# A change to a kernel

A Trainium2 kernel in Tile for eight cores. Each change is traced through the code before it is run; then its result is given, and at the end why.

## The inputs

From the reference program:

~~~python
kernel_name = 'mk_conv_seq_d1_conv_nhwc768_a81cee'
_drawn_inputs = setup_float32
def setup_float32(seed: int = 0):
    np.random.seed(seed)
    _w = jnp.asarray
    def _rec_inputs():
        import jax
        import jax.numpy as jnp
        _gk = jax.random.key(0)
        x = -4.65e-05 + 0.9999 * jax.random.normal(jax.random.fold_in(_gk, 1), (4, 128, 128, 768), jnp.float32)
        return x
    x = _rec_inputs()
    def _L0_conv_setup():
        import jax, jax.numpy as jnp
        import numpy as np
        B, H, W, C = (4, 128, 128, 768)
        NUM_BLOCKS = 8
        BLOCK = C // NUM_BLOCKS
        HSF = 1
        SCALE = 0.02
        LAMBD = 0.01
        HARD_FRAC = 1.0
        def softshrink(v, lambd):
            return jnp.where(v > lambd, v - lambd, jnp.where(v < -lambd, v + lambd, 0.0))
        key = jax.random.key(0)
        ks = jax.random.split(key, 5)
        return {'x': jax.random.normal(ks[0], (B, H, W, C), dtype=jnp.float32), 'w1': SCALE * jax.random.normal(ks[1], (2, NUM_BLOCKS, BLOCK, BLOCK * HSF), dtype=jnp.float32), 'b1': SCALE * jax.random.normal(ks[2], (2, NUM_BLOCKS, BLOCK * HSF), dtype=jnp.float32), 'w2': SCALE * jax.random.normal(ks[3], (2, NUM_BLOCKS, BLOCK * HSF, BLOCK), dtype=jnp.float32), 'b2': SCALE * jax.random.normal(ks[4], (2, NUM_BLOCKS, BLOCK), dtype=jnp.float32)}
    _L0_conv_all = _L0_conv_setup()
    _L0_conv_in = {k: v for k, v in _L0_conv_all.items() if k in ('w1', 'b1', 'w2', 'b2', )}
    del _L0_conv_all
    return {
        "x": x,
        "L0_conv_w1": _L0_conv_in["w1"],
        "L0_conv_b1": _L0_conv_in["b1"],
        "L0_conv_w2": _L0_conv_in["w2"],
        "L0_conv_b2": _L0_conv_in["b2"],
    }
def setup_float32(seed=0):
    import zlib
    import numpy as np
    out = dict(_drawn_inputs(seed))
    spreads = {}
    factors = {'L0_conv_b1': 8.0}
    for name, (base, spread) in spreads.items():
        noise = np.random.default_rng([zlib.crc32(name.encode()), seed]).standard_normal(out[name].shape)
        drawn = base * np.exp(spread * noise) if base else spread * noise
        out[name] = jnp.asarray(drawn.astype(out[name].dtype))
    for name, factor in factors.items():
        out[name] = (out[name] * factor).astype(out[name].dtype)
    return out
def setup_inputs():
    return {k: jnp.asarray(v).astype(jnp.bfloat16) for k, v in setup_float32(0).items()}
~~~

## The kernel

This version passes the check below.

~~~python
from contextlib import ExitStack
import ml_dtypes
import numpy as np
from concourse import mybir
from concourse.libnrt import PhysicalAddress, logical_to_physical_core_id
from concourse.kernels.custom_comms.operand import get_peer_info
BF = mybir.dt.bfloat16
F32 = mybir.dt.float32
ALU = mybir.AluOpType
AF = mybir.ActivationFunctionType
NARM = 128
NODE = 128
LAM = 0.01
B, H, W, C, BLK = 4, 128, 128, 768, 96
CH = 4
NCH = H // CH
NB = 6
LAG = 3
KG = 4
def input_shard_spec():
    eight = ("core_a", "core_b", "hbm")
    return {
        "x": (None, None, None, eight),
        "L0_conv_w1": (None, eight, None, None),
        "L0_conv_b1": (None, eight, None),
        "L0_conv_w2": (None, eight, None, None),
        "L0_conv_b2": (None, eight, None),
    }
def _core(arm, r):
    base = arm.logical - arm.logical % 8
    return PhysicalAddress.from_phys(logical_to_physical_core_id((base + r) % NODE, arm.node_id_4, trn_type="TRN2"))
def _mask(arm, r):
    return get_peer_info(_core(arm, r), _core(arm, 0)).peer_dma_mask
def _tables():
    n = np.arange(128)
    s = 1.0 / np.sqrt(128.0)
    k65 = np.arange(65)
    k63 = np.arange(1, 64)
    ang = lambda a, b: 2 * np.pi * np.outer(a, b) / 128.0
    fa = np.concatenate([np.cos(ang(n, k65)), -np.sin(ang(n, k63))], 1) * s
    c63, s63 = np.cos(ang(n, k63)), np.sin(ang(n, k63))
    c0, c64 = np.ones((128, 1)), np.cos(ang(n, np.array([64])))
    fbr = np.concatenate([c63, c0, -s63, c64], 1) * s
    fbi = np.concatenate([s63, c0, c63, -c64], 1) * s
    kh = np.concatenate([k63, [0], 128 - k63, [64]])
    cc = np.cos(ang(kh, n)) * s
    cs = -np.sin(ang(kh, n)) * s
    alpha = np.full(65, 2.0)
    alpha[0] = alpha[64] = 1.0
    wd = np.concatenate([alpha[:, None] * np.cos(ang(k65, n)), -2.0 * np.sin(ang(k63, n))], 0) * s
    return [t.astype(ml_dtypes.bfloat16) for t in (fa, fbr, fbi, cc, cs, wd, np.eye(128))]
class Unit:
    def __init__(self, tc, x, consts, pools, split):
        self.tc, self.nc, self.x = tc, tc.nc, x
        self.k = consts
        self.p = pools
        self.split = split
        self.turn = 0
        self.pend = []
    def load_later(self, b, gate=False):
        nc = self.nc
        xt = self.p["x"][b % len(self.p["x"])]
        if gate:
            nc.scalar.copy(xt[:, 0, 0:1], self.k["zero"][:, 0:1])
        nc.sync.dma_start(out=xt[:], in_=self.x[b].rearrange("h w c -> w h c"))
        return xt
    def warm(self, n):
        pw = self.bank([128, 2, 512], "pw")
        for i in range(n):
            self.nc.tensor.matmul(pw[:, i % 2, :], self.k["zero"][:, 0:128], self.k["zero"][:], start=True, stop=True)
    def fill(self, n):
        pw = self.p["pv"].tile([128, 512], F32, name="pw", tag="pv")
        for i in range(n):
            self.nc.tensor.matmul(pw[:], self.k["zero"][:, 0:128], self.k["zero"][:], start=True, stop=True)
    def bank(self, shape, name):
        return self.p["pb"].tile(shape, F32, name=name, tag="pb")
    def evac(self, i, out, in_, split=False):
        if (self.split or split) and i % 2:
            self.nc.vector.tensor_copy(out, in_)
        else:
            self.nc.scalar.copy(out, in_)
    def banks(self, i, name):
        p = self.p
        if i % 2 == 0:
            return [(p["pb"].tile([128, 8, 128], F32, name=name, tag="pb"), 0, 8, i // 2)]
        return [(p[t].tile([128, 4, 128], F32, name=name, tag=t), 4 * e, 4, e) for e, t in enumerate(("po", "pv"))]
    def fwd(self, g, k0, n, a):
        nc, k, p = self.nc, self.k, self.p
        pb = p["pb"].tile([128, KG, 2, 128], F32, name="pb", tag="pb")
        for j in range(n):
            kw = k0 + j
            nc.tensor.matmul(pb[0:96, j, 0, :], a[:, kw, :], k["fbr"][:], start=True, stop=True)
            im = a[:, 64 + kw, :] if 0 < kw < 64 else k["zero"][:, 0:96]
            nc.tensor.matmul(pb[0:96, j, 1, :], im, k["fbi"][:], start=True, stop=True)
        xg = k["xg"][g % len(k["xg"])]
        xb = p["xb"].tile([96, KG, 2, 128], BF, name="xb")
        nc.scalar.copy(xb[:, 0:n], pb[0:96, 0:n])
        nc.vector.tensor_copy(xg[0:96, 0:n, :, 63:128:64], xb[:, 0:n, :, 63:128:64])
        ins = [xb[:, 0:n, t].rearrange("p n (a s) -> p n a s", a=2)[:, :, :, 0:63] for t in range(2)]
        for half, op in ((0, ALU.add), (64, ALU.subtract)):
            nc.vector.tensor_tensor(xg[0:96, 0:n, :, half:half + 63], ins[0], ins[1], op)
        return xg
    def aside(self):
        if self.pend:
            self.pend.pop(0)()
    def mlp1(self, g, n, xg):
        nc, k, p = self.nc, self.k, self.p
        og = k["og"][g % len(k["og"])]
        for t, (wa, wp, wm) in enumerate((("wr0", "wi1n", "wr1"), ("wr1", "wr0", "wr0n"))):
            po = p["po"].tile([128, KG, 128], F32, name="po", tag="po")
            nc.tensor.matmul(po[0:96, 0:n], k[wa][:], xg[:, 0:n, 0, :], start=True, stop=False)
            nc.tensor.matmul(po[0:96, 0:n, 0:64], k[wp][0:96], xg[0:96, 0:n, 1, 0:64], start=False, stop=False)
            nc.tensor.matmul(po[0:96, 0:n, 64:128], k[wm][0:96], xg[0:96, 0:n, 1, 64:128], start=False, stop=True)
            nc.scalar.activation(og[0:96, t, 0:n], po[0:96, 0:n], AF.Relu)
        return og
    def mlp2(self, n, og, v):
        nc, k, p = self.nc, self.k, self.p
        for j0 in range(0, n, 2):
            m = min(2, n - j0)
            pv = p["pv"].tile([128, 2, 192], F32, name="pv", tag="pv")
            for j in range(m):
                nc.tensor.matmul(pv[:, j], og[:, 0, j0 + j, :], k["m2r"][:], start=True, stop=False)
                nc.tensor.matmul(pv[:, j], og[0:96, 1, j0 + j, :], k["m2i"][0:96], start=False, stop=True)
            self.evac(j0 // 2, v[:, j0:j0 + m].rearrange("p n r c -> p n (r c)"), pv[:, 0:m])
    def shrink(self, k0, n, v):
        nc = self.nc
        s = self.p["s"]
        t = self.p["t"].tile([128, 2 * KG, 2, BLK], BF, name="t")
        lo, hi = max(k0, 1), min(k0 + n, 64)
        ops = [lambda: nc.vector.tensor_scalar(t[:, 0:n], v[:, 0:n], -LAM, LAM, ALU.max, ALU.min)]
        for q in range(2):
            ops.append(lambda q=q: nc.vector.tensor_tensor(s[q][:, k0:k0 + n, :], v[:, 0:n, q], t[:, 0:n, q], ALU.subtract))
        if hi > lo:
            ops += [
                lambda: nc.vector.tensor_copy(s[0][:, 64 + lo:64 + hi, :], s[1][:, lo:hi, :]),
                lambda: nc.vector.tensor_scalar(s[1][:, 64 + lo:64 + hi, :], s[0][:, lo:hi, :], -1.0, None, ALU.mult),
            ]
        self.pend += ops
    def widths(self, j, xt, first):
        a = self.p["s"][0]
        parts = self.banks(j, "pa") if first else [(self.bank([128, 8, 128], "pa"), 0, 8, 0)]
        for pa, d, m, e in parts:
            c0 = 8 * j + d
            for i in range(m):
                self.nc.tensor.matmul(pa[:, i, :], xt[:, :, c0 + i], self.k["fa"][:], start=True, stop=True)
            self.evac(e, a[:, :, c0:c0 + m], pa[:].rearrange("p c s -> p s c"))
        if first and j == 5:
            self.warm(18)
    def modes(self):
        a = self.p["s"][0]
        groups = [(k0, KG) for k0 in range(0, 64, KG)] + [(64, 1)]
        ng = len(groups)
        f, o, v, start = {}, {}, None, 0
        for i in range(ng + 3):
            if 0 <= i - 2 < ng:
                o[i - 2] = self.mlp1(i - 2, groups[i - 2][1], f[i - 2])
            g = i - 3
            if g >= 0:
                k0, n = groups[g]
                if v is None:
                    v, start = self.p["v"].tile([128, 2 * KG, 2, BLK], BF, name="v"), k0
                d = k0 - start
                self.mlp2(n, o[g], v[:, d:d + n])
                if d or g >= ng - 3:
                    self.shrink(start, d + n, v)
                    v = None
            if i < ng:
                f[i] = self.fwd(i, *groups[i], a)
                for _ in range(2 + i % 2):
                    self.aside()
            else:
                while self.pend:
                    self.aside()
            yield i
        self.warm(9)
    def heights(self, j):
        nc, k = self.nc, self.k
        s, z = self.p["s"], self.p["s"][1]
        for pc, d, m, e in self.banks(j, "pc"):
            c0 = 8 * j + d
            for i in range(m):
                nc.tensor.matmul(pc[:, i, :], s[0][:, :, c0 + i], k["cc"][:], start=True, stop=False)
                nc.tensor.matmul(pc[:, i, :], s[1][:, :, c0 + i], k["cs"][:], start=False, stop=True)
            self.evac(e, z[:, :, c0:c0 + m], pc[:].rearrange("p c h -> p h c"))
    def spatial(self, xt, j, last):
        nc, k = self.nc, self.k
        z = self.p["s"][1]
        for pd, d, m, e in self.banks(j if last else 1, "pd"):
            pd = pd[:].rearrange("p (a q) s -> p a (q s)", q=4)[:, :, 0:384]
            h0 = 8 * j + d
            xv = xt[:, h0:h0 + m, :].rearrange("p (a h) c -> p a (h c)", h=4)
            act = e % 2 == 0 if last else j in (6, 13, 15)
            for i in range(m // 4):
                nc.tensor.matmul(pd[:, i], k["wd"][:], z[:, h0 + 4 * i:h0 + 4 * i + 4, :], start=True, stop=not act)
            if act:
                for i in range(m // 4):
                    nc.tensor.matmul(pd[:, i], k["eye"][:], xv[:, i], start=False, stop=True)
                nc.scalar.copy(xv, pd)
            else:
                nc.vector.tensor_tensor(xv, pd, xv, ALU.add)
    def run(self, rows, early):
        xts = self.p["x"]
        for b in range(B):
            done = 0
            def step():
                nonlocal done
                if b and done < H // 8:
                    self.spatial(xts[b - 1], done, False)
                    done += 1
                    rows(b - 1, 8 * done)
            for j in range(BLK // 8):
                self.widths(j, xts[b], b == 0)
                if j:
                    step()
            step()
            step()
            step()
            if b == 0:
                self.k["derive"]()
                self.warm(3)
            for i in self.modes():
                if i < 2:
                    step()
                    if b == 0:
                        self.fill(3)
                if b == 0 and i == 4:
                    early()
            for j in range(BLK // 8):
                self.heights(j)
        for j in range(H // 8):
            self.spatial(xts[B - 1], j, True)
            rows(B - 1, 8 * j + 8)
def _body_562f5b4a6fd3_kernel(tc, ins, outs):
    nc = tc.nc
    x, out = ins["x"], outs[0]
    w1, b1, w2, b2 = (ins["L0_conv_" + s] for s in ("w1", "b1", "w2", "b2"))
    pid = nc.partition_id()
    n_arr = CH * (3 * 16 + 4 * 8)
    with tc.sbuf_pool(name="const", bufs=1) as cp:
        k = {}
        xts = [cp.tile([128, H, BLK], BF, name=f"x{i}") for i in range(B)]
        ss = cp.tile([128, 2, 128, BLK], BF, name="ss")
        k["zero"] = cp.tile([128, 512], BF, name="zero")
        nc.vector.memset(k["zero"][:], 0.0)
        nc.scalar.activation(k["zero"][:, 0:1], k["zero"][:, 0:1], AF.Relu)
        names = ("fa", "fbr", "fbi", "cc", "cs", "wd", "eye")
        drams = [nc.inline_tensor(tab, name="tab_" + name) for name, tab in zip(names, _tables())]
        for name in names:
            k[name] = cp.tile([128, 128], BF, name=name)
        nc.sync.dma_start(out=k["fa"][:], in_=drams[0][:, :])
        for c0 in range(0, BLK, 48):
            nc.sync.dma_start(out=xts[0][:, :, c0:c0 + 48], in_=x[0, :, :, c0:c0 + 48].rearrange("h w c -> w h c"))
        for name, dram in list(zip(names, drams))[1:3]:
            nc.gpsimd.dma_start(out=k[name][:], in_=dram[:, :])
        for name, j in (("wr0", 0), ("wr1", 1)):
            k[name] = cp.tile([97, 96], BF, name=name)
            nc.gpsimd.dma_start(out=k[name][0:96, :], in_=w1[j, 0])
            nc.gpsimd.dma_start(out=k[name][96:97, :], in_=b1[j])
        k["m2r"] = cp.tile([97, 192], BF, name="m2r")
        k["m2i"] = cp.tile([97, 192], BF, name="m2i")
        for j in range(2):
            nc.gpsimd.dma_start(out=k["m2r"][0:96, 96 * j:96 * j + 96], in_=w2[j, 0])
            nc.gpsimd.dma_start(out=k["m2r"][96:97, 96 * j:96 * j + 96], in_=b2[j])
        for name, dram in list(zip(names, drams))[3:]:
            nc.gpsimd.dma_start(out=k[name][:], in_=dram[:, :])
        k["xg"], k["og"] = [], []
        for i in range(3):
            xg = cp.tile([97, KG, 2, 128], BF, name=f"xg{i}")
            nc.vector.memset(xg[96:97], 1.0)
            k["xg"].append(xg)
        for i in range(2):
            og = cp.tile([97, 2, KG, 128], BF, name=f"og{i}")
            nc.vector.memset(og[96:97], 1.0)
            k["og"].append(og)
        for name in ("wi1n", "wr0n"):
            k[name] = cp.tile([97, 96], BF, name=name)
        def derive():
            nc.vector.tensor_scalar(k["wi1n"][0:96, :], k["wr1"][0:96, :], -1.0, None, ALU.mult)
            nc.vector.tensor_scalar(k["wr0n"][0:96, :], k["wr0"][0:96, :], -1.0, None, ALU.mult)
            nc.vector.tensor_scalar(k["m2i"][0:96, 0:96], k["m2r"][0:96, 96:192], -1.0, None, ALU.mult)
            nc.vector.tensor_copy(k["m2i"][0:96, 96:192], k["m2r"][0:96, 0:96])
        k["derive"] = derive
        land = [cp.tile([128, CH, C], BF, name=f"land{i}") for i in range(NB)]
        with tc.collective(replica_groups=[list(range(8))], shared_outs=[l[:] for l in land], sems=2 * NB) as cc:
            arr, cred = cc.sems[:NB], cc.sems[NB:]
            def pools(stack):
                return {
                    "x": xts,
                    "ss": ss,
                    "s": [ss[:, 0], ss[:, 1]],
                    "xb": stack.enter_context(tc.sbuf_pool(name="xb", bufs=2)),
                    "t": stack.enter_context(tc.sbuf_pool(name="t", bufs=1)),
                    "v": stack.enter_context(tc.sbuf_pool(name="v", bufs=2)),
                    "pb": stack.enter_context(tc.psum_pool(name="pb", bufs=2)),
                    "po": stack.enter_context(tc.psum_pool(name="po", bufs=2)),
                    "pv": stack.enter_context(tc.psum_pool(name="pv", bufs=2)),
                }
            with tc.If(pid == 0) as cmp:
                with ExitStack() as st:
                    p = pools(st)
                    u = Unit(tc, x, k, p, True)
                    u.warm(30)
                    cc.wait_entry_barrier(synchronizes=[l[:] for l in land])
                    total = B * NCH
                    nxt = 0
                    def rows(b, h):
                        nonlocal nxt
                        while nxt < (b * H + h) // CH:
                            n, slot = nxt, land[nxt % NB]
                            h0 = (n % NCH) * CH
                            cc.wait_inc(arr[n % NB], n_arr, acquire=[slot[:]], block_collective=True)
                            nc.gpsimd.tensor_copy(slot[:, :, 0:BLK], xts[b][:, h0:h0 + CH, :])
                            nc.sync.dma_start(out=out[b, h0:h0 + CH].rearrange("h w c -> w h c"), in_=slot[:])
                            old = n - LAG
                            if old >= 0 and old + NB < total:
                                cc.remote_sem_update_broadcast(cred[old % NB], release=[land[old % NB][:]])
                                cc.wait_inc(cred[old % NB], 2, block_collective=True)
                            nxt += 1
                    u.run(rows, lambda: [u.load_later(b, b == 1) for b in range(1, B)])
            with cmp.Else():
                with ExitStack() as st:
                    p = pools(st)
                    u = Unit(tc, x, k, p, True)
                    u.warm(30)
                    nxt = 0
                    def rows(b, h):
                        nonlocal nxt
                        while nxt < (b * H + h) // CH:
                            n, h0 = nxt, (nxt % NCH) * CH
                            slot = land[n % NB]
                            if n >= NB:
                                cc.wait_inc(cred[n % NB], 2, acquire=[slot[:]], block_collective=True)
                            for arm in tc.SwitchCoreId([mybir.EngineType.Pool], n=NARM):
                                r = arm.logical % 8
                                if r == 0:
                                    continue
                                pa = _core(arm, 0)
                                for q in range(CH):
                                    cc.remote_dma(slot[:, q, r * BLK:(r + 1) * BLK], xts[b][:, h0 + q, :],
                                                  remote_sem=arr[n % NB], pid=pa.pnc, routing_id=pa.rid,
                                                  dma_engine_mask=_mask(arm, r))
                            nxt += 1
                    u.run(rows, lambda: [u.load_later(b, b == 1) for b in range(1, B)])
def kernel(tc, ins, outs):
    with tc.manual_schedule():
        _body_562f5b4a6fd3_kernel(tc, ins, outs)
~~~

## The check

Each version is built for the chip and then run in the instruction-level simulator with its race detector on. The run must end, and the outputs must be finite and agree with the reference within bounds. A version can fail by a data race, a semaphore race, a deadlock, NaN or inf, wrong values, a read of memory that it has not written, or a refusal by the build. The simulator fills memory that was never written with NaN and refuses most reads of bytes that still belong to an earlier tile. Tile gives a tile its slot at its first write; tiles of one tag take their slots in the order in which the code first writes them, while other ready work may be reordered; a deadlock over slots is found when the kernel is built.

## Change 1, to the kernel above

~~~diff
--- before.py
+++ after.py
@@ -57,6 +57,7 @@
         self.split = split
         self.turn = 0
         self.pend = []
+        self.late = []
     def load_later(self, b, gate=False):
         nc = self.nc
         xt = self.p["x"][b % len(self.p["x"])]
@@ -113,7 +114,7 @@
             nc.tensor.matmul(po[0:96, 0:n, 64:128], k[wm][0:96], xg[0:96, 0:n, 1, 64:128], start=False, stop=True)
             nc.scalar.activation(og[0:96, t, 0:n], po[0:96, 0:n], AF.Relu)
         return og
-    def mlp2(self, n, og, v):
+    def mlp2(self, n, og, v, tail):
         nc, k, p = self.nc, self.k, self.p
         for j0 in range(0, n, 2):
             m = min(2, n - j0)
@@ -121,8 +122,8 @@
             for j in range(m):
                 nc.tensor.matmul(pv[:, j], og[:, 0, j0 + j, :], k["m2r"][:], start=True, stop=False)
                 nc.tensor.matmul(pv[:, j], og[0:96, 1, j0 + j, :], k["m2i"][0:96], start=False, stop=True)
-            self.evac(j0 // 2, v[:, j0:j0 + m].rearrange("p n r c -> p n (r c)"), pv[:, 0:m])
-    def shrink(self, k0, n, v):
+            self.evac(0 if tail else j0 // 2, v[:, j0:j0 + m].rearrange("p n r c -> p n (r c)"), pv[:, 0:m])
+    def shrink(self, k0, n, v, tail):
         nc = self.nc
         s = self.p["s"]
         t = self.p["t"].tile([128, 2 * KG, 2, BLK], BF, name="t")
@@ -130,7 +131,12 @@
         ops = [lambda: nc.vector.tensor_scalar(t[:, 0:n], v[:, 0:n], -LAM, LAM, ALU.max, ALU.min)]
         for q in range(2):
             ops.append(lambda q=q: nc.vector.tensor_tensor(s[q][:, k0:k0 + n, :], v[:, 0:n, q], t[:, 0:n, q], ALU.subtract))
-        if hi > lo:
+        if tail and hi > lo:
+            self.late += [
+                lambda: nc.scalar.copy(s[0][:, 64 + lo:64 + hi, :], s[1][:, lo:hi, :]),
+                lambda: nc.scalar.mul(s[1][:, 64 + lo:64 + hi, :], s[0][:, lo:hi, :], -1.0),
+            ]
+        elif hi > lo:
             ops += [
                 lambda: nc.vector.tensor_copy(s[0][:, 64 + lo:64 + hi, :], s[1][:, lo:hi, :]),
                 lambda: nc.vector.tensor_scalar(s[1][:, 64 + lo:64 + hi, :], s[0][:, lo:hi, :], -1.0, None, ALU.mult),
@@ -144,14 +150,15 @@
             for i in range(m):
                 self.nc.tensor.matmul(pa[:, i, :], xt[:, :, c0 + i], self.k["fa"][:], start=True, stop=True)
             self.evac(e, a[:, :, c0:c0 + m], pa[:].rearrange("p c s -> p s c"))
-        if first and j == 5:
-            self.warm(18)
+        if first and j == 7:
+            self.warm(7)
     def modes(self):
         a = self.p["s"][0]
         groups = [(k0, KG) for k0 in range(0, 64, KG)] + [(64, 1)]
         ng = len(groups)
         f, o, v, start = {}, {}, None, 0
         for i in range(ng + 3):
+            ready, self.late = self.late, []
             if 0 <= i - 2 < ng:
                 o[i - 2] = self.mlp1(i - 2, groups[i - 2][1], f[i - 2])
             g = i - 3
@@ -160,9 +167,9 @@
                 if v is None:
                     v, start = self.p["v"].tile([128, 2 * KG, 2, BLK], BF, name="v"), k0
                 d = k0 - start
-                self.mlp2(n, o[g], v[:, d:d + n])
+                self.mlp2(n, o[g], v[:, d:d + n], g >= ng - 4)
                 if d or g >= ng - 3:
-                    self.shrink(start, d + n, v)
+                    self.shrink(start, d + n, v, g >= ng - 3)
                     v = None
             if i < ng:
                 f[i] = self.fwd(i, *groups[i], a)
@@ -171,7 +178,10 @@
             else:
                 while self.pend:
                     self.aside()
+                for op in ready:
+                    op()
             yield i
+        assert not self.late and not self.pend
         self.warm(9)
     def heights(self, j):
         nc, k = self.nc, self.k
@@ -181,6 +191,7 @@
             for i in range(m):
                 nc.tensor.matmul(pc[:, i, :], s[0][:, :, c0 + i], k["cc"][:], start=True, stop=False)
                 nc.tensor.matmul(pc[:, i, :], s[1][:, :, c0 + i], k["cs"][:], start=False, stop=True)
+            e = {10: 0, 11: 1 - e}.get(j, e)
             self.evac(e, z[:, :, c0:c0 + m], pc[:].rearrange("p c h -> p h c"))
     def spatial(self, xt, j, last):
         nc, k = self.nc, self.k
@@ -223,7 +234,7 @@
                     step()
                     if b == 0:
                         self.fill(3)
-                if b == 0 and i == 4:
+                if b == 0 and i == 0:
                     early()
             for j in range(BLK // 8):
                 self.heights(j)
@@ -248,8 +259,8 @@
         for name in names:
             k[name] = cp.tile([128, 128], BF, name=name)
         nc.sync.dma_start(out=k["fa"][:], in_=drams[0][:, :])
-        for c0 in range(0, BLK, 48):
-            nc.sync.dma_start(out=xts[0][:, :, c0:c0 + 48], in_=x[0, :, :, c0:c0 + 48].rearrange("h w c -> w h c"))
+        for c0, c1 in ((0, 64), (64, BLK)):
+            nc.sync.dma_start(out=xts[0][:, :, c0:c1], in_=x[0, :, :, c0:c1].rearrange("h w c -> w h c"))
         for name, dram in list(zip(names, drams))[1:3]:
             nc.gpsimd.dma_start(out=k[name][:], in_=dram[:, :])
         for name, j in (("wr0", 0), ("wr1", 1)):
@@ -281,7 +292,8 @@
             nc.vector.tensor_copy(k["m2i"][0:96, 96:192], k["m2r"][0:96, 0:96])
         k["derive"] = derive
         land = [cp.tile([128, CH, C], BF, name=f"land{i}") for i in range(NB)]
-        with tc.collective(replica_groups=[list(range(8))], shared_outs=[l[:] for l in land], sems=2 * NB) as cc:
+        pre = cp.tile([128, 8, 16], BF, name="pre")
+        with tc.collective(replica_groups=[list(range(8))], shared_outs=[l[:] for l in land] + [pre[:]], sems=2 * NB) as cc:
             arr, cred = cc.sems[:NB], cc.sems[NB:]
             def pools(stack):
                 return {
@@ -299,8 +311,8 @@
                 with ExitStack() as st:
                     p = pools(st)
                     u = Unit(tc, x, k, p, True)
-                    u.warm(30)
-                    cc.wait_entry_barrier(synchronizes=[l[:] for l in land])
+                    u.warm(41)
+                    cc.wait_entry_barrier(synchronizes=[l[:] for l in land] + [pre[:]])
                     total = B * NCH
                     nxt = 0
                     def rows(b, h):
@@ -308,8 +320,8 @@
                         while nxt < (b * H + h) // CH:
                             n, slot = nxt, land[nxt % NB]
                             h0 = (n % NCH) * CH
-                            cc.wait_inc(arr[n % NB], n_arr, acquire=[slot[:]], block_collective=True)
                             nc.gpsimd.tensor_copy(slot[:, :, 0:BLK], xts[b][:, h0:h0 + CH, :])
+                            cc.wait_inc(arr[n % NB], n_arr if n else n_arr // CH * (CH + 1), acquire=[slot[:, :, BLK:]], block_collective=True)
                             nc.sync.dma_start(out=out[b, h0:h0 + CH].rearrange("h w c -> w h c"), in_=slot[:])
                             old = n - LAG
                             if old >= 0 and old + NB < total:
@@ -321,7 +333,7 @@
                 with ExitStack() as st:
                     p = pools(st)
                     u = Unit(tc, x, k, p, True)
-                    u.warm(30)
+                    u.warm(41)
                     nxt = 0
                     def rows(b, h):
                         nonlocal nxt
@@ -340,7 +352,18 @@
                                                   remote_sem=arr[n % NB], pid=pa.pnc, routing_id=pa.rid,
                                                   dma_engine_mask=_mask(arm, r))
                             nxt += 1
-                    u.run(rows, lambda: [u.load_later(b, b == 1) for b in range(1, B)])
+                    def first():
+                        for b in range(1, B):
+                            u.load_later(b, b == 1)
+                        for arm in tc.SwitchCoreId([mybir.EngineType.Pool], n=NARM):
+                            r = arm.logical % 8
+                            if r == 0:
+                                continue
+                            pa = _core(arm, 0)
+                            cc.remote_dma(pre[:, r, :], xts[0][:, 0, 0:16],
+                                          remote_sem=arr[0], pid=pa.pnc, routing_id=pa.rid,
+                                          dma_engine_mask=_mask(arm, r))
+                    u.run(rows, first)
 def kernel(tc, ins, outs):
     with tc.manual_schedule():
         _body_562f5b4a6fd3_kernel(tc, ins, outs)
~~~

### Trace

1. The hunks, in order.
- `self.late = []`: a new Python list.
- `mlp2(..., tail)`: `evac(0 if tail else j0 // 2, ...)` sends the tail's `pv` tiles to ScalarE.
- `shrink(..., tail)`: the two mirror writes into `s[0]` and `s[1]` at `64+lo:64+hi` go to `self.late`, as `nc.scalar.copy` and `nc.scalar.mul`.
- `widths`: `warm(18)` at j=5 becomes `warm(7)` at j=7, tag `pb`.
- `modes`: swaps `late` into `ready`, runs `ready` after the drain, adds an assert.
- `heights`: `e` is remapped for j=10 and 11.
- `run`: `early()` moves from i=4 to i=0.
- The load of `xts[0]` is split 64/32 rather than 48/48.
- `pre` [128, 8, 16] joins `shared_outs` and the entry barrier.
- `warm(30)` becomes `warm(41)`.
- Core 0's `rows`: the copy precedes `wait_inc`, the count differs for n=0, and the acquire is `slot[:, :, BLK:]`.
- The peers' `first()`: the loads, then one remote DMA into `pre[:, r, :]` on `arr[0]`.

2. Does any late operation run too early, or never? `ng` is 17 and g = i-3. At g=12, d=0 and no shrink runs. At g=13, i=16, `shrink(48, 8, v, False)` runs with its mirrors in `pend`. At g=14, i=17, `shrink(56, 4, v, True)` puts three operations in `pend` and two in `late`. The `else` branch drains `pend`; `ready` was taken before, so it is empty. At i=18, `ready` holds g=14's pair, g=15 puts its own pair in the fresh `late`, `pend` drains, and the first pair runs. At i=19, g=16 has lo=64 and hi=64, so it adds no mirror, and g=15's pair runs. The loop ends there with both lists empty, and the assert holds.

3. Are the values right? For g=14 the copy is `s[0][:, 120:124] <- s[1][:, 56:60]` and the mul is `s[1][:, 120:124] <- -s[0][:, 56:60]`. Both sources were written by the subtracts drained at i=17. The closures capture each call's own `lo` and `hi`. `fwd` reads `a[:, 64 + kw]` up to kw=63 at i=15, and index 64 at i=16, before these overwrites. ScalarE may read and write SBUF in bf16, and the Trainium skill's ScalarE page lists a constant multiply and a plain copy on that engine. VectorE to ScalarE order follows from Tile's dependencies on `ss`. `heights` is emitted after the generator ends, so it reads finished columns.

4. PSUM. Tag `pb` has two slots of [128, 8, 128] fp32, 4 KiB or two banks each; `po` and `pv` have two one-bank slots each: 4+2+2 = 8 banks. `warm(7)` alternates the halves of one `pb` tile with `start=True` and nothing reads it. For `heights`, j=10 gives e=5 then 0, hence ScalarE; j=11 gives 0,1 then 1,0, so `po` goes to VectorE and `pv` to ScalarE. Each tile has one evacuating engine, and live tiles hold different banks. In `mlp2` the tail's two `pv` tiles are both evacuated by ScalarE in turn, with the same byte range of `v` as before. Nothing collides.

5. `early()` at i=0 of batch 0. `load_later` writes `xts[1..3]`; the gate writes `xts[1][:, 0, 0:1]` and the load then overwrites it. Nothing reads these tiles before batch 1. The split load covers columns 0:64 and 64:96, so every column of `xts[0]` has a writer before `widths` reads it. The Trainium skill's DMA limit of 65,535 descriptors per engine is far off: 128 x 128 runs over 16 engines is about 1,024.

6. Semaphore `arr[0]`. `n_arr` is 4 x (48 + 32) = 320, one q being worth 80 over seven peers. The `pre` DMA uses the same `_mask(arm, r)`, so it adds another 80. The n=0 wait is 320 // 4 x 5 = 400, exactly everything sent before it. For n=6 the peers first wait for `cred[0]`, which core 0 sends at n=3 (old=0), after the 400 wait. Hence no n=6 increment can meet the first wait. At the last use, n=126 on slot 0, the count is 320 again. The count closes.

7. Core 0's earlier copy. For n=6, `nc.gpsimd.tensor_copy(slot[:, :, 0:BLK], ...)` now runs before the wait. Might a peer write those bytes? Peers have r from 1 to 7 and write `r * BLK:(r + 1) * BLK`, columns 96 to 767. The copy writes 0 to 95, so the bytes are disjoint. Against the old output DMA reading slot 0 at n=0, Tile records a write after a read on the same tile. The release at n=3 also names the whole tile and so follows that DMA. The new output DMA reads `slot[:]`: its first 96 columns depend on the copy, the rest on the acquire. The narrowed acquire covers exactly the remote bytes.

8. `pre`. Seven peers write `pre[:, r, :]`, disjoint 16-element slices; nobody reads it, so no NaN can leave it. It is in `shared_outs` and in `synchronizes`, and the 400 wait covers its arrival before core 0 ends. Could the early send deadlock? Core 0 reaches its entry barrier before `u.run`, without needing data from the peers, so they are not held by a cycle.

9. The sender's source. `xts[0][:, 0, 0:16]` is loaded before `widths`, so the read has defined bytes. Later, in batch 1, `spatial(xts[0], 0, False)` writes rows 0 to 7 of that tile through `nc.vector.tensor_tensor(xv, pd, xv, ALU.add)`. In the old code a remote DMA's source is never rewritten afterwards, so this is a new write after a remote read. What orders it? Tile's access history records the source as read by the DMA, and a later write to the tile gets a wait. Nothing printed shows that wait missing.

10. Space per partition, in bytes. `xts` 98,304; `ss` 49,152; `zero` 1,024; tables 1,792; `wr0`, `wr1`, `m2r`, `m2i` 1,152; `xg` 6,144; `og` 4,096; the negated weights 384; `land` 36,864; `pre` 256; `xb` 4,096; `t` 3,072; `v` 6,144. The sum is 212,480. The Trainium skill's SBUF page leaves about 208 KiB, about 212,800, so about 300 bytes stay free. It fits, narrowly.

11. Weighing. The deferred mirrors, the counts and the disjoint columns all close. The riskiest new access is the peers' remote read of `xts[0]` followed by batch 1's `spatial`; the dependency that Tile records on `xts[0]` closes it. The narrow space sum is the second risk. The forecast is a pass.

Verdict before the run: it passes the check (chance of passing: 70 in 100).

### Result

The version passed the check.

## Why change 1 passed

A near version failed with a data race:

~~~text
concourse.bass_interp.WorkerRaceCondition: Worker process crashed during simulation: 1 (exit code 1)
Worker 1 raised bass_rust.RaceCondition: Multi-core race on land0_154: prior op issued by core 2, current op issued by core 2 (detected on core 0)
WRITE(land0_154) without proper synchronization with prior op WRITE(land0_154) that updates collective_0_88 to 16, but this WRITE only waited on collective_0_88 >= 0.
[cut]
~~~

From that version to this one:

~~~diff
--- before.py
+++ after.py
@@ -293,5 +293,6 @@
         k["derive"] = derive
         land = [cp.tile([128, CH, C], BF, name=f"land{i}") for i in range(NB)]
-        with tc.collective(replica_groups=[list(range(8))], shared_outs=[l[:] for l in land], sems=2 * NB) as cc:
+        pre = cp.tile([128, 8, 16], BF, name="pre")
+        with tc.collective(replica_groups=[list(range(8))], shared_outs=[l[:] for l in land] + [pre[:]], sems=2 * NB) as cc:
             arr, cred = cc.sems[:NB], cc.sems[NB:]
             def pools(stack):
@@ -312,5 +313,5 @@
                     u = Unit(tc, x, k, p, True)
                     u.warm(41)
-                    cc.wait_entry_barrier(synchronizes=[l[:] for l in land])
+                    cc.wait_entry_barrier(synchronizes=[l[:] for l in land] + [pre[:]])
                     total = B * NCH
                     nxt = 0
@@ -360,5 +361,5 @@
                                 continue
                             pa = _core(arm, 0)
-                            cc.remote_dma(land[0][:, 0, r * BLK:(r + 1) * BLK], xts[0][:, 0, :],
+                            cc.remote_dma(pre[:, r, :], xts[0][:, 0, 0:16],
                                           remote_sem=arr[0], pid=pa.pnc, routing_id=pa.rid,
                                           dma_engine_mask=_mask(arm, r))
~~~

The riskiest addition is the peers' early send, which raises `arr[0]` before the first row group is sent. In the near version it wrote `land[0][:, 0, r * BLK:(r + 1) * BLK]`. `rows` at n=0, q=0 has the same core write those same bytes again through `cc.remote_dma(slot[:, q, r * BLK:(r + 1) * BLK], ...)`, since slot 0 is `land[0]`.

For n below NB no `cred` wait precedes that send, so nothing makes it wait for the first one to land. The message says this: two writes to `land0_154`, both issued by core 2, the prior one raising `collective_0_88` (likely `arr[0]`) to 16, the later one waiting only for `>= 0`.

The message reports two unsynchronized writes, and the Trainium skill's DMA page agrees: two DMA writes of the same bytes are not ordered by going through the same engine, which is no substitute for a wait on the first one's completion semaphore. Had the first write landed last, it would have left a raw row of `xts[0]` in the output (not run).

Here the target is `pre[:, r, :]`, which no other line writes. The signal still counts, and core 0 waits for `n_arr // CH * (CH + 1)`: 320 plus 80, or 400. `pre[:]` is also in `shared_outs` and in `synchronizes`, so core 0's entry barrier covers it.

On a chip. No chip run of this version is shown, and a pass in the simulator leaves that open.

The trace in hindsight. Step 6 is the firmest: 80 per `q`, 320 for four, 400 with the early send, and no n=6 increment before core 0's credit at n=3.

Step 8 closes `pre` by its disjoint slices and the absence of a reader. It compares peers with each other and does not ask whether one core's early send could meet its own n=0 send, which is the hazard the near run exposed.

Step 9 rested on Tile's access history, and step 11 took that tracking as closing the risk. The pass settles, for the simulator, that the later `spatial` write to `xts[0]` is not reported as a race. Step 10's sum recounts to 212,480, leaving about 300 bytes; the build accepted it.

To carry over. When an extra remote send is added ahead of the regular ones, compare its target bytes with the same core's next send to that buffer, and recount the receiver's wait on the shared semaphore.
